# A change to a kernel

A Trainium2 kernel in raw Bass. Each change is traced through the code before it is run; then its result is given, and at the end why.

## The inputs

From the reference program:

~~~python
kernel_name = 'mk_adaln_attn_ffn_d1_seqx_r4_aaa5e3'
~~~

The reference program's inputs, by name, type and shape:

~~~text
x: float32 [64, 64, 256]
cond_64: float32 [64, 64]
fside_16xSxS_0: float32 [16, 64, 64]
mask_BxS_bk0: bool [64, 64]
L0_cond_wt: float32 [8, 256]
L0_cond_wg: float32 [8, 64]
L0_cond_w_gate: float32 [8, 256, 128]
L0_cond_w_up: float32 [8, 256, 128]
L0_cond_w_down: float32 [8, 128, 256]
L0_cond_sw_gate: float32 [256, 256]
L0_cond_sw_up: float32 [256, 256]
L0_cond_sw_down: float32 [256, 256]
L0_attn_Wq: float32 [256, 256]
L0_attn_Wk: float32 [256, 256]
L0_attn_Wv: float32 [256, 256]
L0_attn_Wo: float32 [256, 256]
L0_attn_rel_emb: float32 [32, 16]
L0_cond2_g_in: float32 [256]
L0_cond2_null_attn_bias: float32 [16]
L0_cond2_Wq: float32 [256, 1024]
L0_cond2_Wkv: float32 [256, 128]
L0_cond2_Wo: float32 [1024, 256]
L0_cond2_g_out: float32 [256]
L0_ffn_router_w: float32 [64, 256]
L0_ffn_correction_bias: float32 [64]
L0_ffn_up_w: float32 [64, 256, 128]
L0_ffn_down_w: float32 [64, 128, 256]
L0_ffn_shared_up_w: float32 [256, 512]
L0_ffn_shared_down_w: float32 [512, 256]
~~~

## The kernel

This version passes the check below. Parts that the changes do not touch are left out, as marked.

~~~python
import math
from collections import namedtuple
from contextlib import ExitStack
import numpy as np
import concourse.bass as bass
from concourse import mybir
F32 = mybir.dt.float32
F32R = mybir.dt.float32r
U8 = mybir.dt.uint8
ALU = mybir.AluOpType
ACT = mybir.ActivationFunctionType
AX = mybir.AxisListType
P = 128
SEQS, S, D = 64, 64, 256
T = SEQS * S
NT = T // P
BT = 512
NB = T // BT
TPB = BT // P
SPB = BT // S
C = D // P
# ... lines 22 to 27 left out
H2, DH2 = 16, 64
J2 = H2 // 2
KN = S + 1
# ... lines 31 to 53 left out
    runs, at = [], 0
# ... lines 55 to 63 left out
        self.eng, self.sem, self.per, self.k = eng, sem, per, 0
        self.base = turn * per + start if per else start
    def done(self, ins):
        self.k += 1
        ins.then_inc(self.sem, 1)
        self.eng.wait_ge(self.sem, self.base + self.k)
    def close(self):
        assert self.k == self.per, (self.k, self.per)
def wait(eng, sem, value):
    if not (isinstance(value, int) and value <= 0):
        eng.wait_ge(sem, value)
# ... lines 75 to 83 left out
def build(nc, x, xT, condT, cond, bias2, mask, w1gate, w1up, w1down, wtT, wgT,
# ... lines 85 to 87 left out
    with ctx:
# ... lines 89 to 97 left out
        ps = ctx.enter_context(nc.psum_tensor("ps", [P, 8, 512], F32))
# ... lines 99 to 102 left out
        ident = sb("ident", [P, P])
# ... lines 104 to 106 left out
        wq, wk, wv, wo = (wide[:, A1_FREE + i * C * D:A1_FREE + (i + 1) * C * D].rearrange("p (c n) -> p c n", c=C)
# ... lines 108 to 120 left out
        runs = bucket_runs()
        slots8 = x_slots.rearrange("(g b p) d -> g p b d", p=P, b=8)
        def make_identity(pool, seen, done):
            pool.memset(ident[:], 0.0).then_inc(seen, 1)
            pool.wait_ge(seen, 1)
            pool.affine_select(out=ident[:], in_=ident[:], compare_op=ALU.not_equal, fill=1.0, base=0,
# ... lines 127 to 141 left out
        def router1():
            ph = ExitStack()
            with ph:
# ... lines 145 to 162 left out
                def _(sp):
# ... lines 164 to 172 left out
                    for dst, src in ((wq, wqT), (wk, wkT), (wv, wvT), (wo, woT)):
                        sp.dma_start(dst, src.rearrange("(c p) n -> p c n", p=P)).then_inc(a1_in, 16)
                    sp.wait_ge(rel_sb, len(runs))
                    sp.dma_start(rel_rows.rearrange("q h r -> h q r"),
                                 reld.unsqueeze(1).to_broadcast([H1, S, REL])).then_inc(rel_out, 16)
# ... lines 178 to 194 left out
                def _(pe):
# ... lines 196 to 198 left out
                    def body(b):
# ... lines 200 to 202 left out
                        pe.matmul(ps[:, 0, :], wg[:],
                                  cT[:, bass.ds(b * SPB, SPB)].unsqueeze(2).to_broadcast([P, SPB, S]),
# ... lines 205 to 207 left out
                        for t in range(TPB):
                            last = pe.transpose(ps[:, 1, t * P:(t + 1) * P], lT[:, t * P:(t + 1) * P], ident[:])
# ... lines 210 to 212 left out
                def _(act):
                    def body(b):
# ... lines 215 to 217 left out
                        act.copy(xh[:, :, bass.ds(b * BT, BT)], feat[:, :, bass.ds(b * BT, BT)]).then_inc(xh_ready, 1)
                    turns(act, NB, body)
                    act.wait_ge(w_in[0], 48)
                    act.copy(wh[:, 0, :], wf[:, 0, :]).then_inc(wh_ready, 1)
# ... lines 222 to 224 left out
                def _(dve):
                    dve.wait_ge(rel_in, 16)
                    for lo, hi, bucket in runs:
                        dve.tensor_copy(reld[:, lo:hi], rel[:, bucket:bucket + 1].to_broadcast([H1, hi - lo])
# ... lines 229 to 240 left out
                    dve.tensor_tensor(s1[:], s1[:], stat[:].unsqueeze(2).to_broadcast([P, NT, E1]),
# ... lines 242 to 245 left out
                    st.done(dve.tensor_tensor(s1[:], s1[:], stat[:].unsqueeze(2).to_broadcast([P, NT, E1]), ALU.mult))
# ... lines 247 to 258 left out
                    dve.tensor_tensor(comb1[:, :, 0:E1], s1[:], stat[:].unsqueeze(2).to_broadcast([P, NT, E1]),
                                      ALU.mult)
                    dve.memset(comb1[:, :, E1:N1], 1.0)
        def experts():
# ... lines 263 to 265 left out
            with ph:
# ... lines 267 to 288 left out
                def _(sp):
                    def body(i):
# ... lines 291 to 293 left out
                        for g in range(NBLK // 8 // (TURNS - 1)):
                            sp.dma_start(slots8[bass.ds(i * (NBLK // 8 // (TURNS - 1)) + g, 1)]
                                         .rearrange("o p b d -> p (o b) d"),
                                         pad_row.unsqueeze(1).to_broadcast([P, 8, ROW])).then_inc(padded, 16)
# ... lines 298 to 336 left out
                def _(act):
                    def weights(pair, w):
                        act.wait_ge(w_in[w], (pair + 1) * 48)
                        wait(act, y_ps, (pair * 2 + w - 1) * NB)
                        act.copy(wh[:, w, :], wf[:, w, :]).then_inc(wh_ready, 1)
                    def body(turn, final):
                        for n in range(PER):
# ... lines 344 to 349 left out
                            act.copy(hh[:, n % 2, :], h[:, n % 2, :]).then_inc(hh_ready, 1)
# ... lines 351 to 399 left out
        def attention1(ph, flat, later):
# ... lines 401 to 404 left out
            PAIRS, RG = H1 // 2, 4
# ... lines 406 to 419 left out
            pT = flat[:, 4096:6144].rearrange("p (w j q) -> p w j q", w=2, j=PAIRS)
# ... lines 421 to 423 left out
            oT = part(2 * C * P).rearrange("p (w c q) -> p w c q", w=2, c=C)
            bst = sb("bst", [P, 6])
# ... lines 426 to 430 left out
            pT_ps, pT_sb, o_ps, oT_sb, yo_ps, added, stats, tile_done = (
                sem(n) for n in ("pT_ps", "pT_sb", "o_ps", "oT_sb", "yo_ps", "added", "stats", "tile_done"))
# ... lines 433 to 454 left out
            def gpsimd_program(pool):
# ... lines 456 to 469 left out
                def keys_apart(b, c):
# ... lines 471 to 473 left out
                    pool.tensor_tensor(kpd[:, b % 2, c], kk.unsqueeze(2).to_broadcast([P, SPB, 2, S]),
                                       own2[:].unsqueeze(1).unsqueeze(3).to_broadcast([P, SPB, 2, S]),
                                       ALU.mult).then_inc(kpd_ready, 1)
                def shift(n):
                    q = sc[:, n % TPB]
                    pool.wait_ge(s_max, n + 1)
                    pool.tensor_tensor(q, q, mx[:, n % TPB].unsqueeze(2).to_broadcast([P, H1, S]),
                                       ALU.subtract).then_inc(s_sh, 1)
                def normalize(n):
                    q = sc[:, n % TPB]
                    pool.wait_ge(r_ready, n + 1)
                    pool.tensor_tensor(q, q, rs[:, n % TPB].unsqueeze(2).to_broadcast([P, H1, S]),
# ... lines 486 to 501 left out
            def tensor_program(pe):
                def item(k):
# ... lines 504 to 507 left out
                    elif i < 2:
                        for t in range(TPB):
                            last = pe.transpose(ps[:, 1, t * P:(t + 1) * P],
                                                acc[:, b * TPB + t, i * P:(i + 1) * P], ident[:])
# ... lines 512 to 538 left out
                def transpose_p(n):
                    pe.wait_ge(p_ready, n + 1)
                    wait(pe, pT_sb, n)
                    for j in range(PAIRS):
                        last = pe.transpose(ps[:, 6 + j // 4, (j % 4) * P:(j % 4 + 1) * P],
                                            sc[:, n % TPB, 2 * j:2 * j + 2, :].rearrange("p h k -> p (h k)"),
                                            ident[:])
                    last.then_inc(pT_ps, 1)
                def outputs(n):
                    b, t = n // TPB, n % TPB
                    pe.wait_ge(pT_sb, n + 1)
# ... lines 550 to 552 left out
                    for c in range(C):
                        for s in range(2):
                            for jj in range(4):
                                j = 4 * c + jj
                                last = pe.matmul(ps[32 * jj:32 * (jj + 1), 0, c * P + s * S:c * P + (s + 1) * S],
                                                 vbd[:, b % 2, t, j, s].rearrange("p h d -> p (h d)"),
                                                 pT[:, n % 2, j, s * S:(s + 1) * S], start=True, stop=True)
                    last.then_inc(o_ps, 1)
                def project(n):
                    pe.wait_ge(oT_sb, n + 1)
                    for c in range(C):
                        last = pe.matmul(ps[:, 0, D:2 * D], oT[:, n % 2, c, :], wo[:, c, :],
# ... lines 565 to 593 left out
            def scalar_program(act):
                def item(k):
# ... lines 596 to 604 left out
                    if i == 0:
                        act.copy(hT[:, 0, :], ps[:, 1, :]).then_inc(item_out, 1)
                    elif i < 4:
                        wait(act, kpd_ready, (b - 1) * C + i - 1)
                        act.copy(kT[:, i - 2, :], ps[:, 1, :]).then_inc(item_out, 1)
# ... lines 610 to 613 left out
                    else:
# ... lines 615 to 617 left out
                        for dst, src in value_parts(b, 0):
                            last = act.copy(dst, src)
# ... lines 620 to 623 left out
                def transposed_p(n):
                    act.wait_ge(pT_ps, n + 1)
                    wait(act, o_ps, n - 1)
                    act.copy(pT[:, n % 2].rearrange("p j q -> p (j q)"), ps[:, 6:8, :].rearrange("p a b -> p (a b)")
                             ).then_inc(pT_sb, 1)
                def output(n):
                    act.wait_ge(o_ps, n + 1)
                    wait(act, yo_ps, n - 1)
                    act.copy(oT[:, n % 2].rearrange("p c q -> p (c q)"), ps[:, 0, 0:C * P]).then_inc(oT_sb, 1)
# ... lines 633 to 651 left out
            def vector_program(dve):
# ... lines 653 to 684 left out
                def projected(n):
# ... lines 686 to 691 left out
                    dve.bn_stats(bst[:], acc[:, n, :]).then_inc(stats, 1)
                    dve.wait_ge(stats, n + 1)
                    dve.bn_aggr(mv1[:, n, :], bst[:]).then_inc(tile_done, 1)
# ... lines 695 to 724 left out
        def attention2(ph, flat):
# ... lines 726 to 734 left out
            wq = piece(C * H2 * DH2).rearrange("p (c n) -> p c n", c=C)
            wkv = sb("wkv", [P, C, 2 * DH2])
            wkk = sb("wkk", [P, C, 2, DH2])
            wo = piece(J2 * D).rearrange("p (j n) -> p j n", j=J2)
            gin = sb("gin", [P, C])
            bias = piece(2 * J2 * KN).rearrange("p (h j k) -> p h j k", h=2, j=J2)
            mask8 = sb("mask8", [P, NT, S], U8)
            madd = piece(NT * KN).rearrange("p (t k) -> p t k", t=NT)
            bm = piece(4 * J2 * KN).rearrange("p (w h j k) -> p w h j k", w=2, h=2, j=J2)
            xb = piece(TPB * D).rearrange("p (t d) -> p t d", t=TPB)
            xT_ = piece(C * BT).rearrange("p (c t) -> p c t", c=C)
            q = piece(J2 * BT).rearrange("p (j t) -> p j t", j=J2)
            k = piece(SPB * KN).rearrange("p (s k) -> p s k", s=SPB)
            v = sb("v", [P, SPB, DH2])
# ... lines 749 to 762 left out
            sc = over([2, 2, 4, KN], False)
            mx = sb("mx", [P, 2, 8])
            rs = sb("rs", [P, 2, 8])
            pT = flat[:, 4096:5120].rearrange("p (a j q) -> p a j q", a=2, j=4)
            pn = flat[:, 5120:6144].rearrange("p (a j h k) -> p a j h k", a=2, j=4, h=2)
            vnull, vminus = sb("vnull", [P, 1]), sb("vminus", [1, DH2])
            oT = over([J2, P])
            bst = sb("bst", [P, 6])
# ... lines 771 to 774 left out
            causal, madd_ready, kk_ready, null_ready, vnull_in = (
                sem(n) for n in ("causal", "madd_ready", "kk_ready", "null_ready", "vnull_in"))
# ... lines 777 to 780 left out
            pT_ps, pT_sb, o_ps, oT_sb, yo_ps, tile_done, dve_step = (
                sem(n) for n in ("pT_ps", "pT_sb", "o_ps", "oT_sb", "yo_ps", "tile_done", "dve_step"))
# ... lines 783 to 785 left out
            before = sb("before", [P, P])
            ones = sb("ones", [P, P])
# ... lines 788 to 832 left out
            att = part(TPB * D).rearrange("p (t d) -> p t d", t=TPB)
# ... lines 834 to 838 left out
            route_in, made, init, eps_added, rooted, zc_ready, z_ready = (
                sem(n) for n in ("route_in", "made", "init", "eps_added", "rooted", "zc_ready", "z_ready"))
            score_ready, sel_ready, rank_read = sem("score_ready"), sem("sel_ready"), sem("rank_read")
            relu_ready, h_ready, sy_done, z_staged, w_staged, tables, tables_out, route_step = (
                sem(n) for n in ("relu_ready", "h_ready", "sy_done", "z_staged", "w_staged",
                                 "tables", "tables_out", "route_step"))
            sent = [sem(f"sent{t}") for t in range(TPB)]
            FILLS = 5
            HB = 2 * TPB
            M = NB * HB
            END = M + 19
            def pieces(b, i):
                r, nxt = b - 1, b + 1
                return (
                    (("Q", b, 1, 2), ("KV", b, 1)),
                    (("Q", b, 1, 3), ("X", nxt, 0), ("D", b - 2, 0)),
                    (("Q", nxt, 0, 0),),
                    (("Z", r, 0), ("Z", r, 1), ("Q", nxt, 0, 1), ("D", b - 2, 1)),
                    (("L", r), ("U", r, 0)),
                    (("U", r, 1), ("Q", nxt, 0, 2), ("Q", nxt, 0, 3), ("KV", nxt, 0)),
                    (("U", r, 2), ("X", nxt, 1), ("U", r, 3)),
                    (("R", r), ("Q", nxt, 1, 0), ("Q", nxt, 1, 1)))[i]
            def present(piece):
                return (1 if piece[0] in ("Q", "KV", "X") else 0) <= piece[1] < NB
            place = {}
            for m in range(END):
                for piece in pieces(m // HB, m % HB):
                    if present(piece):
                        place[piece] = len(place) % 2, len(place) // 2 + 1
            def routed(m):
                return [(r, m - HB * (r + 1)) for r in (m // HB - 1, m // HB - 2, m // HB - 3) if 0 <= r < NB]
            def load(sp):
                sp.dma_start(gin[:], g_in).then_inc(small_in, 16)
                sp.dma_start(wkv[:], wkv2.rearrange("(c p) n -> p c n", p=P)).then_inc(wkv_in, 16)
                for h in range(2):
                    sp.dma_start(bias[0:S, h, :, 0:S],
# ... lines 875 to 881 stand in the diff
                    sp.dma_start(k[h * DH2:(h + 1) * DH2, :, S:KN],
                                 cond[0, :].rearrange("(d o) -> d o", o=1).unsqueeze(1)
                                 .to_broadcast([DH2, SPB, 1])).then_inc(null_ready, 16)
                for h in range(2):
                    sp.dma_start(vnull[h * DH2:(h + 1) * DH2], cond[1, :].rearrange("(d o) -> d o", o=1)
                                 ).then_inc(vnull_in, 16)
                sp.dma_start(vminus[:], cond[1:2, :]).then_inc(vnull_in, 16)
                sp.dma_start(wq, wq2.rearrange("(c p) n -> p c n", p=P)).then_inc(w_in, 16)
                sp.dma_start(wo, wo2.rearrange("(j p) n -> p j n", p=P)).then_inc(wo_in, 16)
                sp.dma_start(goutb[:], g_row.to_broadcast([P, D])).then_inc(route_in, 16)
                sp.dma_start(cb[:], cbias.rearrange("(o e) -> o e", o=1).to_broadcast([P, E2])).then_inc(route_in, 16)
                sp.dma_start(rw[:], rwT.rearrange("(c p) e -> p c e", p=P)).then_inc(route_in, 16)
                for s in range(2):
                    sp.dma_start(mask8[s * S:(s + 1) * S],
                                 mask.rearrange("(t s) k -> s t k", s=2)[s:s + 1]
                                 .to_broadcast([S, NT, S])).then_inc(mask_in, 16)
            def sync_program(sp):
                sp.dma_start(w_su, up2s).then_inc(route_in, 16)
                sp.dma_start(w_sd, down2s).then_inc(route_in, 16)
                sp.wait_ge(tile_done, NT)
                sp.dma_start(w_up, up2).then_inc(w_res, 16)
                sp.wait_ge(z_staged, NT)
                sp.wait_ge(w_staged, NT)
                for bank in range(2):
                    sp.wait_ge(freed[bank], max(count for at_, count in place.values() if at_ == bank))
                sp.dma_start(w_dn[:, 0:EARLY], down2[:, 0:EARLY]).then_inc(wd_in, 16)
                sp.wait_ge(tables, 1)
                sp.dma_start(block_expert.rearrange("(c p) -> p c", p=P).unsqueeze(2), be_i[:].unsqueeze(2)
                             ).then_inc(tables_out, 16)
                sp.wait_ge(tables_out, 16)
            def pool_constants(pool):
                pool.memset(before[:], 1.0).then_inc(made, 1)
                pool.wait_ge(made, 1)
                pool.affine_select(out=before[:], in_=before[:], compare_op=ALU.is_gt, fill=0.0, base=0,
                                   pattern=[[1, P]], channel_multiplier=-1).then_inc(made, 1)
                pool.memset(ones[:], 1.0).then_inc(made, 1)
# ... lines 918 to 920 left out
            def causal_bias(pool):
                pool.wait_ge(bias_in, 32)
                for h in range(2):
                    pool.affine_select(out=bias[0:S, h, :, 0:S], in_=bias[0:S, h, :, 0:S], compare_op=ALU.is_ge,
                                       fill=MASKED, base=0, pattern=[[0, J2], [-1, S]], channel_multiplier=1
                                       ).then_inc(causal, 1)
            def gpsimd_program(pool):
                pool.wait_ge(causal, 3)
                pool.wait_ge(bias2_in, 64)
                pool.wait_ge(madd_ready, 1)
                def bias_mask(n):
                    wait(pool, s_add, 2 * (n - 1))
                    pool.tensor_tensor(bm[:, n % 2].rearrange("p h j k -> p (h j) k"),
                                       bias.rearrange("p h j k -> p (h j) k"),
                                       madd[:, n:n + 1, :].to_broadcast([P, H2, KN]),
                                       ALU.add).then_inc(bm_ready, 1)
                def normalize(m):
                    pool.wait_ge(r_ready, m + 1)
                    wait(pool, pT_ps, m - 1)
                    pool.tensor_tensor(pn[:, m % 2].rearrange("p j h k -> p h j k"), sc[:, m % 2, :, :, 0:S],
                                       rs[:, m % 2].rearrange("p (h j) -> p h j", h=2).unsqueeze(3).to_broadcast([P, 2, 4, S]),
# ... lines 942 to 947 left out
                    for k_ in range(K2 // 2 * (i % 2), K2 // 2 * (i % 2 + 1)):
                        pool.indirect_dma_start(
                            out=x_slots, out_offset=bass.IndirectOffsetOnAxis(ap=sidx[:, t, k_:k_ + 1], axis=0),
                            in_=stage[:, t, k_, :], in_offset=None).then_inc(sent[t], 16)
                bias_mask(0)
                normalize(0)
                bias_mask(1)
                for m in range(END):
                    if m + 1 < M:
                        normalize(m + 1)
                    if m % 2 == 1 and (m + 3) // 2 < NT:
                        bias_mask((m + 3) // 2)
                    for r, age in routed(m):
                        if 11 <= age < 11 + HB:
                            send(r, age - 11)
                for t in range(TPB):
                    pool.wait_ge(sent[t], NB * 16 * K2)
            def tensor_program(pe):
                def ready(*names):
                    for bank in range(2):
                        counts = [place[name][1] for name in names if name in place and place[name][0] == bank]
                        if counts:
                            pe.wait_ge(freed[bank], max(counts))
                def opened(name):
                    bank, count = place[name]
                    wait(pe, freed[bank], count - 1)
                    return ps[:, 4 + bank, :], filled[bank]
                def scores(m):
                    b, i, t, g = m // HB, m % HB, m // 2 % TPB, m % 2
                    if i % 4 == 0:
                        u = i // 4
                        ready(*[("Q", b, u, jj) for jj in range(4)], ("KV", b, u))
                    wait(pe, s_add, m)
                    for jj in range(4):
                        j = 4 * g + jj
# ... lines 983 to 989 stand in the diff
                def transpose_p(m):
                    pe.wait_ge(p_ready, m + 1)
                    wait(pe, pT_sb, m - 1)
                    for jj in range(4):
                        last = pe.transpose(ps[:, 6 + m % 2, jj * P:(jj + 1) * P], pn[:, m % 2, jj].rearrange("p h k -> p (h k)"), ident[:])
                    last.then_inc(pT_ps, 1)
                def outputs(m):
                    t = m // 2 % TPB
                    pe.wait_ge(pT_sb, m + 1)
                    wait(pe, oT_sb, m)
                    for s in range(2):
                        for h in range(2):
# ... lines 1002 to 1008 stand in the diff
                    pe.wait_ge(oT_sb, 2 * n + 2)
                    wait(pe, tile_done, n)
                    for j in range(J2):
                        last = pe.matmul(ps[:, 1, 0:D], oT[:, j, :], wo[:, j, :],
                                         start=(j == 0), stop=(j == J2 - 1))
                    last.then_inc(yo_ps, 1)
                def features(b, u):
                    if not present(("X", b, u)):
                        return
                    bank, done = opened(("X", b, u))
                    pe.wait_ge(xb_half, 2 * (b - 1) + u + 1)
                    for c in range(C):
                        for a in range(2):
                            last = pe.transpose(bank[:, (2 * c + a) * P:(2 * c + a + 1) * P],
                                                xb[:, 2 * u + a, c * P:(c + 1) * P], ident[:])
                    last.then_inc(done, 1)
                def keys_values(b, u):
                    if not present(("KV", b, u)):
                        return
                    bank, done = opened(("KV", b, u))
                    ready(("X", b, u))
                    cols = slice(u * 2 * P, (u + 1) * 2 * P)
# ... lines 1031 to 1043 stand in the diff
                        return
                    bank, done = opened(("Q", b, u, jj))
                    ready(("X", b, u))
                    for a in range(2):
                        for c in range(C):
                            last = pe.matmul(bank[:, a * 2 * P:(a + 1) * 2 * P],
                                             wq[:, c, (2 * jj + a) * P:(2 * jj + a + 1) * P],
                                             xT_[:, c, u * 2 * P:(u + 1) * 2 * P], start=(c == 0), stop=(c == C - 1))
                    last.then_inc(done, 1)
                def z_features(r, c):
                    if not present(("Z", r, c)):
                        return
                    bank, done = opened(("Z", r, c))
                    pe.wait_ge(z_ready, r + 1)
                    for t in range(TPB):
                        last = pe.transpose(bank[:, t * P:(t + 1) * P], z[:, r % 2, t, c * P:(c + 1) * P], ident[:])
                    last.then_inc(done, 1)
                def logits(r):
                    if not present(("L", r)):
                        return
                    bank, done = opened(("L", r))
                    ready(("Z", r, 0), ("Z", r, 1))
                    for t in range(TPB):
                        for c in range(C):
                            last = pe.matmul(bank[:, t * E2:(t + 1) * E2], zT[:, c, t * P:(t + 1) * P], rw[:, c, :],
                                             start=(c == 0), stop=(c == C - 1))
                    last.then_inc(done, 1)
                def shared_up(r, i):
                    if not present(("U", r, i)):
                        return
                    bank, done = opened(("U", r, i))
                    for c in range(C):
                        last = pe.matmul(bank, w_su[:, i, c, :], zT[:, c, :], start=(c == 0), stop=(c == C - 1))
                    last.then_inc(done, 1)
                def ranks(r):
                    if not present(("R", r)):
# ... lines 1080 to 1084 left out
                    for t in range(TPB):
                        last = pe.matmul(bank[:, (t + 1) * E2:(TPB + 1) * E2], ones[:],
                                         sel[:, t:t + 1, :].to_broadcast([P, TPB - t, E2]),
# ... lines 1088 to 1104 left out
                for m in range(END):
# ... lines 1106 to 1110 left out
                    if m + 2 < M:
                        scores(m + 2)
                    if m == HB:
                        pe.wait_ge(route_in, FILLS * 16)
                    if i == 0:
                        queries(b, 1, 2)
                        keys_values(b, 1)
                    elif i == 1:
                        queries(b, 1, 3)
                        features(b + 1, 0)
                        shared_down(b - 2, 0)
                    elif i == 2:
                        queries(b + 1, 0, 0)
                    elif i == 3:
                        z_features(b - 1, 0)
                        z_features(b - 1, 1)
                        queries(b + 1, 0, 1)
                        shared_down(b - 2, 1)
                    elif i == 4:
                        logits(b - 1)
                        shared_up(b - 1, 0)
                    elif i == 5:
                        shared_up(b - 1, 1)
                        queries(b + 1, 0, 2)
                        queries(b + 1, 0, 3)
                        keys_values(b + 1, 0)
                    elif i == 6:
                        shared_up(b - 1, 2)
                        features(b + 1, 1)
                        shared_up(b - 1, 3)
                    else:
                        ranks(b - 1)
                        queries(b + 1, 1, 0)
                        queries(b + 1, 1, 1)
                    if i % 2 == 0 and 0 < m <= M:
# ... lines 1146 to 1153 stand in the diff
                last.then_inc(kk_ready, 1)
                act.wait_ge(vnull_in, 48)
                act.activation(vminus[:], vminus[:], ACT.Copy, scale=-1.0).then_inc(kk_ready, 1)
                act.wait_ge(small_in, 16)
            def scalar_program(act):
                def source(name):
                    bank, count = place[name]
                    act.wait_ge(filled[bank], count)
                    return ps[:, 4 + bank, :], freed[bank]
                def exponential(m):
                    act.wait_ge(s_sh, m + 1)
                    act.activation(sc[:, m % 2], sc[:, m % 2], ACT.Exp).then_inc(e_ready, 1)
                def transposed(m):
                    act.wait_ge(pT_ps, m + 1)
                    wait(act, o_ps, m - 1)
                    act.copy(pT[:, m % 2].rearrange("p j q -> p (j q)"), ps[:, 6 + m % 2, :]).then_inc(pT_sb, 1)
                def output(m):
                    g = m % 2
                    act.wait_ge(o_ps, m + 1)
                    wait(act, yo_ps, m // 2)
                    act.activation(oT[:, 4 * g:4 * g + 4, :].rearrange("p j q -> p (j q)"), ps[:, 0, :], ACT.Identity,
                                   bias=vnull[:, 0:1]).then_inc(oT_sb, 1)
                def normalized(b, u):
                    if not 1 <= b < NB:
                        return
                    act.wait_ge(dev_known, 1 if b < 5 else 2)
                    if ("X", b - 1, u) in place:
                        bank, count = place["X", b - 1, u]
                        act.wait_ge(filled[bank], count)
                    for a in range(2):
                        n = b * TPB + 2 * u + a
                        act.activation(xb[:, 2 * u + a, :], acc[:, n, :], ACT.Identity, bias=negm[:, n:n + 1]
                                       ).then_inc(centred, 1)
                    act.wait_ge(centred, 4 * (b - 1) + 2 * u + 2)
                    for a in range(2):
                        n = b * TPB + 2 * u + a
                        last = act.activation(xb[:, 2 * u + a, :], xb[:, 2 * u + a, :], ACT.Copy, scale=rstd[:, n:n + 1])
                    last.then_inc(xb_half, 1)
                def features(b, u):
                    if not present(("X", b, u)):
                        return
                    src, done = source(("X", b, u))
                    for c in range(C):
                        last = act.activation(xT_[:, c, u * 2 * P:(u + 1) * 2 * P], src[:, c * 2 * P:(c + 1) * 2 * P],
                                              ACT.Copy, scale=gin[:, c:c + 1])
                    last.then_inc(done, 1)
                def keys_values(b, u):
                    if not present(("KV", b, u)):
                        return
                    src, done = source(("KV", b, u))
                    act.copy(k[:, 4 * u:4 * u + 4, 0:S], src[:, 0:2 * P].rearrange("p (s k) -> p s k", s=4))
                    for s in range(2):
                        for h in range(2):
                            last = act.copy(
                                v[h * S:(h + 1) * S, 4 * u:4 * u + 4, :].rearrange("p (t s) d -> p t s d", s=2)[:, :, s, :],
                                src[s * S:(s + 1) * S, 2 * P:2 * P + 2 * DH2].rearrange("p (t d) -> p t d", t=2))
                    last.then_inc(done, 1)
                def queries(b, u, jj):
                    if not present(("Q", b, u, jj)):
                        return
                    src, done = source(("Q", b, u, jj))
                    act.activation(q[:, 2 * jj:2 * jj + 2, u * 2 * P:(u + 1) * 2 * P],
                                   src.rearrange("p (j t) -> p j t", j=2), ACT.Copy, scale=DH2 ** -0.5).then_inc(done, 1)
# ... lines 1217 to 1227 left out
                def z_features_0(r):
                    src, done = source(("Z", r, 0))
                    act.copy(zT[:, 0, :], src).then_inc(done, 1)
# ... lines 1231 to 1240 left out
                def stage_z(r, t):
                    wait(act, sent[t], r * 16 * K2)
                    act.copy(stage[:, t, :, 0:D], z[:, r % 2, t, :].unsqueeze(1).to_broadcast([P, K2, D])
# ... lines 1244 to 1292 left out
                        queries(b + 1, 1, 0)
                        queries(b + 1, 1, 1)
            def dve_constants(dve):
                dve.wait_ge(made, 5)
                for zero in (free, used, be):
                    dve.memset(zero[:], 0.0)
                dve.memset(nxt[:], 1.0)
                dve.memset(ones64[:], 1.0)
                dve.tensor_copy(blk[:], blk_i[:])
                dve.tensor_copy(ids[:], ids_i[:]).then_inc(init, 1)
                dve.wait_ge(init, 1)
            def mask_terms(dve):
                dve.wait_ge(mask_in, 32)
                dve.memset(madd[:, :, S:KN], 0.0)
                dve.tensor_scalar(madd[:, :, 0:S], mask8[:], 1.0, -MASKED, ALU.subtract, ALU.mult
                                  ).then_inc(madd_ready, 1)
            def normalized(dve, b):
                for t in range(TPB):
                    n = b * TPB + t
                    last = dve.tensor_scalar(xb[:, t, :], acc[:, bass.ds(n, 1), :].rearrange("p o d -> p (o d)"),
                                             mv1[:, bass.ds(n, 1), 0], rstd[:, bass.ds(n, 1)],
                                             ALU.subtract, ALU.mult)
                last.then_inc(xb_ready, 1)
            ITEMS = 4 + J2
            def on_act(i):
                return i in (0, 2) or i >= 4 and i % 2 == 0
            def item_pe(pe, i, out):
                if i < C:
                    pe.wait_ge(xb_ready, 1)
                    for t in range(TPB):
                        last = pe.transpose(out[:, t * P:(t + 1) * P], xb[:, t, i * P:(i + 1) * P], ident[:])
                elif i == 2:
                    pe.wait_ge(kk_ready, 2)
                    pe.wait_ge(made, 3)
                    pe.wait_ge(null_ready, 32)
                    for c in range(C):
# ... lines 1329 to 1340 stand in the diff
                        last = pe.matmul(out, wq[:, c, (i - 4) * P:(i - 3) * P], xT_[:, c, :],
                                         start=(c == 0), stop=(c == C - 1))
                return last
            def item_act(act, i, src):
                if i == 0:
                    return act.activation(xT_[:, 0, :], src, ACT.Copy, scale=gin[:, 0:1])
                if i == 2:
                    return act.copy(k[:, :, 0:S], src.rearrange("p (s k) -> p s k", s=SPB))
                return act.activation(q[:, i - 4, :], src, ACT.Copy, scale=DH2 ** -0.5)
            def item_dve(dve, i, src):
                if i == 1:
                    return dve.tensor_scalar(xT_[:, 1, :], src, gin[:, 1:2], None, ALU.mult)
                if i == 3:
                    for s in range(2):
                        for h in range(2):
                            last = dve.tensor_copy(
                                v[h * S:(h + 1) * S].rearrange("p (t s) d -> p t s d", s=2)[:, :, s, :],
                                src[s * S:(s + 1) * S, 0:TPB * DH2].rearrange("p (t d) -> p t d", t=TPB))
                    return last
                return dve.tensor_scalar(q[:, i - 4, :], src, DH2 ** -0.5, None, ALU.mult)
            def vector_program(dve):
                def shift(m, st):
                    dve.wait_ge(s_ps, m + 1)
                    dve.wait_ge(bm_ready, m // 2 + 1)
                    wait(dve, p_ready, m - 1)
                    dve.tensor_tensor(sc[:, m % 2], ps[:, 2:4, :].rearrange(
                        "p h (j k) -> p h j k", j=4)[:, :, :, 0:KN], bm[:, m // 2 % 2, :, 4 * (m % 2):4 * (m % 2) + 4, :],
                        ALU.add).then_inc(s_add, 1)
                    dve.wait_ge(s_add, m + 1)
                    s_ = sc[:, m % 2].rearrange("p h j k -> p (h j) k")
                    st.done(dve.tensor_reduce(mx[:, m % 2], s_, AX.X, ALU.max))
                    dve.tensor_tensor(s_, s_, mx[:, m % 2].unsqueeze(2).to_broadcast([P, 8, KN]), ALU.subtract
                                      ).then_inc(s_sh, 1)
                def row_sums(m, st):
                    dve.wait_ge(e_ready, m + 1)
                    st.done(dve.tensor_reduce(rs[:, m % 2], sc[:, m % 2].rearrange("p h j k -> p (h j) k"), AX.X, ALU.add))
                    dve.reciprocal(rs[:, m % 2], rs[:, m % 2]).then_inc(r_ready, 1)
                def projected(n, st):
                    r, t = n // TPB, n % TPB
                    dve.wait_ge(yo_ps, n + 1)
                    if t == 0:
                        wait(dve, zc_ready, r)
                    dve.tensor_copy(att[:, t, :], ps[:, 1, 0:D])
                    st.done(dve.bn_stats(bst[:], ps[:, 1, 0:D]))
                    dve.bn_aggr(mvb[:, t, :], bst[:]).then_inc(tile_done, 1)
                    dve.wait_ge(tile_done, n + 1)
                    if t + 1 == TPB:
                        wait(dve, z_ready, r)
                        dve.tensor_scalar(sd[:], mvb[:, :, 1], EPS, None, ALU.add).then_inc(eps_added, 1)
                def center_z(r, st):
                    dve.wait_ge(rooted, r + 1)
                    st.done(dve.reciprocal(sd[:], sd[:]))
                    wait(dve, z_staged, (r - 1) * TPB)
                    for t in range(TPB):
                        last = dve.scalar_tensor_tensor(z[:, r % 2, t, :], att[:, t, :], mvb[:, t, 0:1], goutb[:],
                                                        ALU.subtract, ALU.mult)
                    last.then_inc(zc_ready, 1)
                def z_features_1(r):
                    bank, count = place["Z", r, 1]
                    dve.wait_ge(filled[bank], count)
                    dve.tensor_copy(zT[:, 1, :], ps[:, 4 + bank, :]).then_inc(freed[bank], 1)
                def scores_of(r, st):
                    bank, count = place["L", r]
                    dve.wait_ge(freed[bank], count)
                    st.done(dve.tensor_scalar(score[:, r % 2], score[:, r % 2], 1.0, None, ALU.add))
                    st.done(dve.reciprocal(score[:, r % 2], score[:, r % 2]))
                    st.done(dve.tensor_tensor(sfc[:], score[:, r % 2], cb[:].unsqueeze(1).to_broadcast([P, TPB, E2]), ALU.add))
                    grp = sfc[:].rearrange("p t (g e) -> p (t g) e", g=GROUPS)
                    dve.tensor_tensor(hi[:], grp[:, :, 0:4], grp[:, :, 4:8], ALU.max)
                    st.done(dve.tensor_tensor(lo[:], grp[:, :, 0:4], grp[:, :, 4:8], ALU.min))
                    def merge(h_, l_, h_out, l_out, tmp, n):
                        dve.tensor_tensor(h_out, h_[:, :, 0:n], h_[:, :, n:2 * n], ALU.max)
                        dve.tensor_tensor(tmp, h_[:, :, 0:n], h_[:, :, n:2 * n], ALU.min)
                        st.done(dve.tensor_tensor(l_out, l_[:, :, 0:n], l_[:, :, n:2 * n], ALU.max))
                        st.done(dve.tensor_tensor(l_out, l_out, tmp, ALU.max))
                    merge(hi[:], lo[:], hi2[:], lo2[:], t2[:], 2)
                    merge(hi2[:], lo2[:], hi[:, :, 0:1], lo[:, :, 0:1], t2[:, :, 0:1], 1)
                    st.done(dve.tensor_tensor(gs[:].rearrange("p t (g o) -> p (t g) o", o=1), hi[:, :, 0:1],
                                              lo[:, :, 0:1], ALU.add))
                def choose(r, st):
                    grp = sfc[:].rearrange("p t (g e) -> p (t g) e", g=GROUPS)
                    for t in range(TPB):
                        last = dve.max(top8[:, t, :], gs[:, t, :])
# ... lines 1424 to 1429 left out
                    st.done(dve.tensor_tensor(grp, grp, gl[:].rearrange("p t g -> p (t g)").unsqueeze(2)
                                              .to_broadcast([P, GR, 8]), ALU.mult))
# ... lines 1432 to 1439 left out
                def weigh(r, st):
# ... lines 1441 to 1445 left out
                    st.done(dve.tensor_tensor(score[:, r % 2], score[:, r % 2], stat[:].unsqueeze(2).to_broadcast([P, TPB, E2]),
# ... lines 1447 to 1458 left out
                def slots_of_blocks(r, st):
                    rank, tot = ranked[:, 0:TPB, :], ranked[:, TPB, :]
                    def over(ap, shape):
                        return ap.unsqueeze(1).to_broadcast(shape)
# ... lines 1463 to 1471 left out
                def slots_of_rows(r, st):
                    rank, tot = ranked[:, 0:TPB, :], ranked[:, TPB, :]
                    def over(ap, shape):
                        return ap.unsqueeze(1).to_broadcast(shape)
# ... lines 1476 to 1479 left out
                    dve.tensor_tensor(le[:], over(end[:], [P, 3, E2]), blk[:].unsqueeze(2).to_broadcast([P, 3, E2]),
                                      ALU.is_le)
                    st.done(dve.tensor_tensor(fresh[:], blk[:], used[:].to_broadcast([P, 3]), ALU.is_ge))
# ... lines 1483 to 1485 left out
                    st.done(dve.tensor_tensor(fresh[:], blk[:], end[:, E2 - 1:E2].to_broadcast([P, 3]), ALU.is_lt))
# ... lines 1487 to 1558 left out
        def attentions():
            ph = ExitStack()
            with ph:
                flat = ph.enter_context(nc.sbuf_tensor("flat", [P, 8192], F32))
# ... lines 1563 to 1585 left out
        def slot_experts():
            ph = ExitStack()
            with ph:
# ... lines 1589 to 1666 left out
                def _(pe):
                    pe.wait_ge(be_in, 16)
                    regs = [pe.alloc_register(name=f"expert{i}") for i in range(GB)]
                    def turn(n, w, q, live, u):
                        if live(0):
# ... lines 1672 to 1674 left out
                            for b in range(GB):
                                for c in range(C):
                                    last = pe.transpose(ps[:, b // 2, (b % 2 * C + c) * P:(b % 2 * C + c + 1) * P],
                                                        xs[:, w % XR, b, c * P:(c + 1) * P], ident[:])
# ... lines 1679 to 1706 left out
                def _(act):
# ... lines 1708 to 1710 left out
                    def turn(n, w, q, live, u):
                        if live(0):
# ... lines 1713 to 1715 left out
                            for b in range(GB):
                                last = act.copy(up[:, w % 2, b], w_up[:, bass.ds(e[b], 1)].rearrange("p o c m -> p (o c) m"))
                            last.then_inc(up_ready, 1)
                            act.wait_ge(t_ps, n + 1)
                            act.copy(xsT[:, w % 2, 0:2].rearrange("p b c m -> p (b c m)"), ps[:, 0, :]).then_inc(t_act, 1)
# ... lines 1721 to 1872 left out
~~~

## The check

Each version is built for the chip and then run in the instruction-level simulator with its race detector on. The run must end, and the outputs must be finite and agree with the reference within bounds. A version can fail by a data race, a semaphore race, a deadlock, NaN or inf, wrong values, a read of memory that it has not written, or a refusal by the build. The simulator fills memory that was never written with NaN and refuses most reads of bytes that still belong to an earlier tile.

## Change 1, to the kernel above

~~~diff
--- before.py
+++ after.py
@@ -875,7 +875,7 @@
                                  bias2.rearrange("(j h) q k -> h q j k", h=2)[h]).then_inc(bias_in, 16)
                 for s in range(2):
                     for h in range(2):
-                        sp.dma_start(bias[s * S:(s + 1) * S, h, :, S:KN],
+                        sp.dma_start(bias[s * S:(s + 1) * S, h ^ s, :, S:KN],
                                      nbias.rearrange("(j h) -> h j", h=2)[h:h + 1].unsqueeze(2)
                                      .to_broadcast([S, J2, 1])).then_inc(bias2_in, 16)
                 for h in range(2):
@@ -983,7 +983,7 @@
                         for s in range(2):
                             for h in range(2):
                                 last = pe.matmul(
-                                    ps[s * S:(s + 1) * S, 2 + h, jj * P:jj * P + KN],
+                                    ps[s * S:(s + 1) * S, 2 + (h ^ s), jj * P:jj * P + KN],
                                     q[h * DH2:(h + 1) * DH2, j, t * P + s * S:t * P + (s + 1) * S],
                                     k[h * DH2:(h + 1) * DH2, 2 * t + s, :], start=True, stop=True)
                     last.then_inc(s_ps, 1)
@@ -1002,7 +1002,8 @@
                             last = pe.matmul(
                                 ps[h * DH2:(h + 1) * DH2, 0, :].rearrange(
                                     "p (j s q) -> p j s q", j=4, s=2)[:, :, s, :],
-                                v[h * S:(h + 1) * S, 2 * t + s, :], pT[h * S:(h + 1) * S, m % 2, :, s * S:(s + 1) * S],
+                                v[(h ^ s) * S:((h ^ s) + 1) * S, 2 * t + s, :],
+                                pT[(h ^ s) * S:((h ^ s) + 1) * S, m % 2, :, s * S:(s + 1) * S],
                                 start=True, stop=True)
                     last.then_inc(o_ps, 1)
                 def project(n):
@@ -1031,13 +1032,13 @@
                     for c in range(C):
                         pe.matmul(bank[:, 0:2 * P], wkk[:, c].rearrange("p a d -> p (a d)"), xT_[:, c, cols],
                                   start=(c == 0), stop=(c == C - 1))
+                    pe.matmul(bank[:, 2 * P:2 * P + 2 * DH2], ones[0:1, :],
+                              vminus[:].unsqueeze(1).to_broadcast([1, 2, DH2]), start=True, stop=False)
                     for a in range(2):
                         for c in range(C):
-                            pe.matmul(bank[:, 2 * P + a * DH2:2 * P + (a + 1) * DH2],
-                                      xT_[:, c, (2 * u + a) * P:(2 * u + a + 1) * P],
-                                      wkv[:, c, DH2:2 * DH2], start=(c == 0), stop=False)
-                        last = pe.matmul(bank[:, 2 * P + a * DH2:2 * P + (a + 1) * DH2], ones[0:1, :], vminus[:],
-                                         start=False, stop=True)
+                            last = pe.matmul(bank[:, 2 * P + a * DH2:2 * P + (a + 1) * DH2],
+                                             xT_[:, c, (2 * u + a) * P:(2 * u + a + 1) * P],
+                                             wkv[:, c, DH2:2 * DH2], start=False, stop=(a == 1 and c == C - 1))
                     last.then_inc(done, 1)
                 def queries(b, u, jj):
                     if not present(("Q", b, u, jj)):
@@ -1146,8 +1147,9 @@
                         project(m // 2 - 1)
             def act_constants(act):
                 act.wait_ge(causal, 2)
-                act.copy(bias[S:P, :, :, 0:S].rearrange("p h j k -> p (h j) k"),
-                         bias[0:S, :, :, 0:S].rearrange("p h j k -> p (h j) k")).then_inc(causal, 1)
+                for h in range(2):
+                    last = act.copy(bias[S:P, 1 - h, :, 0:S], bias[0:S, h, :, 0:S])
+                last.then_inc(causal, 1)
                 act.wait_ge(wkv_in, 16)
                 for h in range(2):
                     last = act.copy(wkk[:, :, h, :], wkv[:, :, 0:DH2])
@@ -1329,12 +1331,12 @@
                         last = pe.matmul(out, wkk[:, c].rearrange("p a d -> p (a d)"), xT_[:, c, :],
                                          start=(c == 0), stop=(c == C - 1))
                 elif i == 3:
+                    pe.matmul(out[:, 0:TPB * DH2], ones[0:1, :], vminus[:].unsqueeze(1).to_broadcast([1, TPB, DH2]),
+                              start=True, stop=False)
                     for t in range(TPB):
                         for c in range(C):
-                            pe.matmul(out[:, t * DH2:(t + 1) * DH2], xT_[:, c, t * P:(t + 1) * P],
-                                      wkv[:, c, DH2:2 * DH2], start=(c == 0), stop=False)
-                        last = pe.matmul(out[:, t * DH2:(t + 1) * DH2], ones[0:1, :], vminus[:],
-                                         start=False, stop=True)
+                            last = pe.matmul(out[:, t * DH2:(t + 1) * DH2], xT_[:, c, t * P:(t + 1) * P],
+                                             wkv[:, c, DH2:2 * DH2], start=False, stop=(t == TPB - 1 and c == C - 1))
                 else:
                     pe.wait_ge(w_in, 16)
                     for c in range(C):
~~~

### Trace

**1. The hunks in order.**
- a. `load`: the null-bias DMA writes `bias[s*S.., h ^ s, :, S:KN]` and increments `bias2_in`.
- b. `scores`: the output bank becomes `2 + (h ^ s)`, with `q` and `k` operands unchanged.
- c. `outputs`: `v` and `pT` are read at partitions `(h ^ s)*S`. The destination stays bank 0, partitions `h*DH2`, columns of `s`.
- d. `keys_values`: one K=1 matmul of `ones` by broadcast `vminus` opens columns 256:384, and the value matmuls accumulate onto it.
- e. `act_constants`: one copy becomes two, swapping heads for rows 64..127, with one `causal` increment.
- f. `item_pe`, i == 3: the same hoist over columns 0:256.

**2. Null column and causal copy (a, e).** Does each row half get one consistent head order? For s=0, h=0,1 the DMA writes slots 0,1. For s=1, h=0 writes slot 1 and h=1 writes slot 0. All four row and slot blocks are still written once, and `bias2_in` still reaches 64.

The copies `bias[S:P, 1 - h, :, 0:S]` from `bias[0:S, h, :, 0:S]` put head 0 in slot 1 and head 1 in slot 0, which agrees with the DMA. Their columns 0:64 do not meet the DMA's column 64. The source is complete at `act.wait_ge(causal, 2)`, after both `affine_select` increments. Both copies are on ScalarE, whose queue is strict FIFO, and the increment sits on the second. The count still reaches 3 for `pool.wait_ge(causal, 3)`. Shapes are [64, 8, 64] on both sides.

**3. Head order through the softmax (b).** Does slot h' mean one thing from scores to outputs? At m=0, jj=0 the matmuls are:
- s=0 h=0: array rows 0–63, bank 2, partitions 0–63.
- s=0 h=1: rows 64–127, bank 3, partitions 0–63.
- s=1 h=0: rows 0–63, bank 3, partitions 64–127.
- s=1 h=1: rows 64–127, bank 2, partitions 64–127.

So for rows of s=1, slot h' holds head h'^1. `shift` adds `bm` slot by slot, and `bm` comes from `bias` in that same order. The mask term is the same for every head. `mx`, `rs` and `pn` work per row and per slot, so they stay consistent. After `transpose_p`, partitions `h'*64..` hold slot h', and columns `s*64..` hold the queries of s. Head h for s is therefore at partitions `(h ^ s)*64`, which is exactly what hunk c reads.

Both halves of `v` hold the same values for one sequence: `v[h * S:(h + 1) * S, ...]` is filled for h=0 and h=1 from the same `src[s * S:...]`. The destination stays at head h's partitions, so `oT`, `vnull` and `wo` see the old layout. Values agree for m=0, for odd m (slots of `pT` and `bm` only alternate) and for the last m=M-1.

**4. PSUM flags in the value hoist (d, f).** Does an early `start=True` damage another group? In `keys_values` the key columns 0:256 are finished by c=1 before the K=1 matmul. The Trainium skill's PSUM page says that `first_mm` clears bits, not data, over the bank, so the keys survive. The K=1 matmul writes all 128 partitions of columns 256:384 and sets their bits. Then a=0 adds to 256:320 and a=1 to 320:384, twice each, none with `start`. Each gets bias plus two products, as before.

In the prologue, columns 0:256 are opened once and t=0..3 each add twice into 64 columns. The broadcast operand counts are 2*64=128 and 4*64=256, matching their outputs and below 512. Matmuls with a broadcast 3-D moving operand already stand in `router1`.

`ones` is ready through `made` at 3 and `vminus` through `kk_ready` at 2. Both are waited on in item 2, before item 3 on the same queue. In the loop these are long past. The completion increment stays on the last matmul. This closes on the waits `pe.wait_ge(kk_ready, 2)` and `pe.wait_ge(made, 3)`.

**5. Row tiles against banks in `scores`.** Does one bank × quadrant receive two row tiles? By step 3, bank 2 quadrants 0–1 come only from rows 0–63, and its quadrants 2–3 only from rows 64–127. Bank 3 is the mirror image. Successive jj repeat the pairing. The bank is now shared between row tiles, but the quadrants are disjoint. Measured collisions are stated for one bank × quadrant, so this does not reach that case. The vendor's whole-bank wording is stricter and leaves some doubt.

**6. Row tiles against banks in `outputs` (c).** The same question, run for m=0, all writing bank 0:
- s=0 h=0: rows 0–63, partitions 0–63, columns of s=0.
- s=0 h=1: rows 64–127, partitions 64–127.
- s=1 h=0: `(0 ^ 1)*S` = 64, so rows 64–127, partitions 0–63, columns of s=1.
- s=1 h=1: rows 0–63, partitions 64–127.

Before the change, rows h always went to partitions h*64, so each quadrant had one row tile. Now quadrants 0–1 of bank 0 get row tile 0 from the first matmul and row tile 1 from the third. Quadrants 2–3 get row tile 1 and then row tile 0. The columns are disjoint, but that does not help: the PSUM page gives the hazard per bank × quadrant, reports that two TensorE writes from different row tiles there raise a collision, and leaves the synchronisation to software.

Is there a wait between them? `pe.wait_ge(pT_sb, m + 1)` and `wait(pe, oT_sb, m)` stand before the loop, and the sole increment is `last.then_inc(o_ps, 1)` after all four. Nothing lies between the first and third matmuls.

Does queue order close it? The TensorE page says matmuls start and complete in program order, yet matmuls in distinct row groups run concurrently. The third shares row group 64–127 with the second, not with the first. In timing, the third probably begins streaming only after the second, when the first has drained. That is likely order, but no semaphore states it.

**7. Other orderings.** Across m, `wait(pe, oT_sb, m)` orders the next `outputs` after the bank 0 read. `scores` still waits on `s_add`. No wait lost its increment, and no tile grew. No deadlock or space fault appears.

**8. Weighing.** Arithmetic, head order, flags and counts all close. The remaining fault is step 6: two row tiles write the same bank and quadrant with no semaphore between them, from the first `outputs` call and on every later one. A detector that takes same-engine order as enough would let it by, so a pass remains quite possible. The forecast is a PSUM conflict reported as a data race.

Verdict before the run: it fails with a data race (chance of passing: 46 in 100).

### Result

The version failed with a data race.

~~~text
PsumBankConflict: PSUM bank conflict (core 0): PE WRITE(ps) and the earlier PE WRITE(ps) both use PSUM bank 0, partitions 0-31, and nothing orders them: the earlier instruction is PE instruction #3604 and engine PE is only synchronized with PE instructions through #3583. PSUM collision: two Tensor Engine matmuls from different row tiles (stationary operands at SBUF partitions 0 and 64, tiling mode 64x64) write the same PSUM bank quadrant (partitions 0-63 and 0-63) without ordering. The PE array runs different row tiles of one tiling mode concurrently; on trn2 this is NRT error 1004 (PSUM_COLLISION) at 4 or more fp32 columns per matmul and silently wrong sums at 1-2 columns.
Prior Instruction I-6167 :  PE Matmult wait:S[a2_pT_sb]>=1 out=[dt.float32@ps_set:[[4096, 64], [128, 4], [1, 64]]] in=[dt.float32@flat_set+4096:[[8192, 64], [128, 4], [1, 64]], dt.float32@a2_v_set:[[512, 64], [1, 64]]] start_tensor_calc=True stop_tensor_calc=True tile_size=(64, 64) tile_position=(0, 0) 
Current Instruction I-6169 :  PE Matmult out=[dt.float32@ps_set+64:[[4096, 64], [128, 4], [1, 64]]] in=[dt.float32@flat_set+528448:[[8192, 64], [128, 4], [1, 64]], dt.float32@a2_v_set+32832:[[512, 64], [1, 64]]] start_tensor_calc=True stop_tensor_calc=True tile_size=(64, 64) tile_position=(64, 0) 
~~~

## Trying a fix

Step 6 of the trace found this. I-6167 is the s=0, h=0 matmul (stationary partition 0, ps columns from 0). I-6169 is s=1, h=0 (stationary partition 64, columns from 64). Both write bank 0, partitions 0-63, and PE is synchronized only through #3583. A semaphore wait between the two s halves is needed.

~~~diff
--- before.py
+++ after.py
@@ -840,4 +840,5 @@
                 sem(n) for n in ("route_in", "made", "init", "eps_added", "rooted", "zc_ready", "z_ready"))
             score_ready, sel_ready, rank_read = sem("score_ready"), sem("sel_ready"), sem("rank_read")
+            o_half = sem("o_half")
             relu_ready, h_ready, sy_done, z_staged, w_staged, tables, tables_out, route_step = (
                 sem(n) for n in ("relu_ready", "h_ready", "sy_done", "z_staged", "w_staged",
@@ -1006,4 +1007,7 @@
                                 pT[(h ^ s) * S:((h ^ s) + 1) * S, m % 2, :, s * S:(s + 1) * S],
                                 start=True, stop=True)
+                        if s == 0:
+                            last.then_inc(o_half, 1)
+                            pe.wait_ge(o_half, m + 1)
                     last.then_inc(o_ps, 1)
                 def project(n):
~~~

Each `outputs` call raises `o_half` once, on its second matmul, and TensorE waits for m + 1 before the s=1 pair. Matmuls complete in order, so that wait covers both s=0 writes. The next increment comes after the wait, so the count cannot race. `o_ps` keeps its count. One more semaphore must fit the limit. `scores` keeps one row tile per bank quadrant, and the flags and head order close in steps 3 and 4, so a pass is likely. Chance of passing: 88 in 100.

The patched version passed the check.

The run confirms that the `o_half` wait orders the two `s` halves of `outputs` and that one more semaphore fits; the patched version was not run on a chip. The patch cures the fault and keeps every hunk. It gives up any overlap between the halves. Writing each product to its operands' own partitions and undoing the swap in `output` is another place to mend, untested.

## Why change 1 failed

The deciding rule comes from the message and the Trainium skill's PSUM page: two row tiles of one tiling mode may not write one bank × quadrant unordered, and disjoint columns do not help. In the original kernel rows `h * S` always went to partitions `h * DH2`, so each quadrant had one row tile.

A chip is exposed too: the PSUM page measures error 1004 at four or more columns, and these matmuls write 256. This pair on a chip is not run.

The trace in hindsight. The forecast was right, and step 6 decided it: its first and third matmuls are the pair in the message.

Step 6 also guesses at timing: the third starts "when the first has drained". It rests that on the row group that the third shares with the second. But the second, at tile (64, 64), and the third, at tile (64, 0), are distinct tiles, and the TensorE page measures distinct tiles running concurrently, with starts about 4 ns apart, also where row and column tiling are combined. A shared row group therefore does not show that the third waits for the second, or that the first has drained. Step 8 supposes a detector that takes same-engine order as enough, and so says "a pass remains quite possible"; the checker does not accept queue order across row tiles.

The swapped head order and the value hoists of steps 2 to 4 remain in the patched version, so the simulator accepts them. The doubt of step 5 is settled for the checker only: `2 + (h ^ s)` passes there. Against the vendor's whole-bank wording it is not run on a chip.

To carry over. When a change moves the operand or output partitions of matmuls with fewer than 128 rows, list row tile, bank and output quadrant for every matmul issued between two waits that cover the matmuls before them; a wait that does not cover the earlier matmul does not end the list. Two row tiles of one tiling mode that write one bank × quadrant need a semaphore wait or an explicit drain between them, or outputs in different banks or quadrants; queue order and disjoint columns do not suffice.
